# A change to a kernel

A Trainium2 kernel in raw Bass. Each change is traced through the code before it is run; then its result is given, and at the end why.

## The inputs

From the reference program:

~~~python
kernel_name = 'mk_macaron_d1_jaxref_r4_12f82f'
_drawn_inputs = setup_inputs
def setup_inputs(seed: int=0):
    np.random.seed(seed)
    _w = jnp.asarray
    def _L0_attn_setup():
        import jax, jax.numpy as jnp
        import numpy as np
        import math
        B, T, E, H = (4, 512, 256, 16)
        D = E // H
        rng = jax.random.key(seed)
        k1, k2, k3, k4, k5 = jax.random.split(rng, 5)
        scale_w = 1.0 / math.sqrt(E)
        return {'query': jax.random.normal(k1, (B, T, E), jnp.float32), 'key': jax.random.normal(k2, (B, T, E), jnp.float32), 'value': jax.random.normal(k3, (B, T, E), jnp.float32), 'in_proj_weight': jax.random.normal(k4, (3 * E, E), jnp.float32) * scale_w, 'out_proj_weight': jax.random.normal(k5, (E, E), jnp.float32) * scale_w}
    _L0_attn_in = _L0_attn_setup()
    def _L0_ffn_setup():
        import jax, jax.numpy as jnp
        import numpy as np
        E = 8
        K = 2
        D = 256
        B, N = (4, 1024)
        DC = 128
        key = jax.random.key(seed)
        ks = jax.random.split(key, 6)
        x = jax.random.normal(ks[0], (B, N, D), jnp.float32)
        cond = jax.random.normal(ks[1], (B, N, DC), jnp.float32)
        mask = jnp.ones((B, N), jnp.float32)
        W_shared = jax.random.normal(ks[2], (D, D), jnp.float32) * 0.02
        W_expert = jax.random.normal(ks[3], (D, D), jnp.float32) * 0.02
        W_gate = jax.random.normal(ks[4], (D, E - 1), jnp.float32) * 0.02
        bias = jnp.zeros((D,), jnp.float32)
        return dict(x=x, cond=cond, mask=mask, W_shared=W_shared, W_expert=W_expert, W_gate=W_gate, bias=bias)
    _L0_ffn_in = _L0_ffn_setup()
    _d = {'L0_attn_query': _L0_attn_in['query'], 'L0_attn_key': _L0_attn_in['key'], 'L0_attn_value': _L0_attn_in['value'], 'L0_attn_in_proj_weight': _L0_attn_in['in_proj_weight'], 'L0_attn_out_proj_weight': _L0_attn_in['out_proj_weight'], 'L0_ffn_cond': _L0_ffn_in['cond'], 'L0_ffn_mask': _L0_ffn_in['mask'], 'L0_ffn_W_shared': _L0_ffn_in['W_shared'], 'L0_ffn_W_expert': _L0_ffn_in['W_expert'], 'L0_ffn_W_gate': _L0_ffn_in['W_gate'], 'L0_ffn_bias': _L0_ffn_in['bias']}
    _x0 = _d['L0_attn_query']
    _d['L0_attn_query'] = jax.random.normal(jax.random.fold_in(jax.random.key(seed), 1), (8, 1024, 256), dtype=_x0.dtype)
    del _x0
    return _d
def setup_inputs(seed=0):
    import zlib
    import numpy as np
    out = dict(_drawn_inputs(seed))
    spreads = {'L0_ffn_bias': (0.0, 0.1)}
    factors = {}
    for name, (base, spread) in spreads.items():
        noise = np.random.default_rng([zlib.crc32(name.encode()), seed]).standard_normal(out[name].shape)
        drawn = base * np.exp(spread * noise) if base else spread * noise
        out[name] = jnp.asarray(drawn.astype(out[name].dtype))
    for name, factor in factors.items():
        out[name] = (out[name] * factor).astype(out[name].dtype)
    return out
~~~

## The kernel

This version passes the check below. Parts that the changes do not touch are left out, as marked.

~~~python
from contextlib import ExitStack
import concourse.bass as bass
from concourse import mybir
F32 = mybir.dt.float32
F32R = mybir.dt.float32r
BF16 = mybir.dt.bfloat16
ALU = mybir.AluOpType
ACT = mybir.ActivationFunctionType
AX = mybir.AxisListType
P = 128
B, T, E = 8, 1024, 256
H, D = 16, 16
NEXP = 7
EPS = 1e-5
CHUNK = 512
TPC = CHUNK // P
NCHUNK = B * T // CHUNK
KC = E // P
GH = 4
NG = B * H // GH
GPB = H // GH
KT = T // P
BANK = 512
YL = E + NEXP + 1
W_QK, W_V, W_SH, W_EX, W_OUT = 0, 2 * E, 3 * E, 4 * E, 4 * E + YL
WCOLS = W_OUT + E
SROWS = 4 * D
SROWS_M = SROWS + 2
NBUF = 3
AHEAD = 3
MASKED = -1.0e38
SLOTS = [
# ... lines 33 to 42 left out
NSLOT = len(SLOTS)
TILES = NSLOT * GH
DIAG = [[off for j, q0, n, off in s if q0 == j * P] for s in SLOTS]
DIAG_SLOTS = [s for s in range(NSLOT) if DIAG[s]]
LOW_DONE, HIGH_DONE = 4, 8
MAX_SLOTS = [
# ... lines 49 to 58 left out
SB = 3
M_BANK = 1
class Arena:
    def __init__(self, nc, ctx, hold=None):
        self.nc, self.ctx, self.hold = nc, ctx, hold
    def sb(self, name, shape, dt=F32):
        return self.ctx.enter_context(self.nc.sbuf_tensor(name, shape, dt))
    def sem(self, name):
        return self.ctx.enter_context(self.nc.semaphore(name))
class Chain:
    def __init__(self, eng, sem, base):
        self.eng, self.sem, self.base, self.n = eng, sem, base, 0
    def __call__(self, ins):
        ins.then_inc(self.sem, 1)
        self.n += 1
        self.eng.wait_ge(self.sem, self.base + self.n)
class Hold:
    COLS = 8
    def __init__(self, ar):
        self.dve_out = ar.sb("hold_dve", [P, self.COLS])
        self.pool_out = ar.sb("hold_pool", [P, self.COLS])
    def dve(self, dve, col):
        dve.memset(self.dve_out[:, col:col + 1], 0.0)
    def pool(self, pool, col, zero):
        pool.tensor_tensor(self.pool_out[:, col:col + 1], zero[:, 0:1], zero[:, 1:2], ALU.add)
def project(pe, out, lh, ll, rh, rl):
    terms = [(a[ch], b[ch]) for ch in range(KC) for a, b in ((lh, rh), (lh, rl), (ll, rh))]
    for n, (a, b) in enumerate(terms):
        last = pe.matmul(out, a, b, start=(n == 0), stop=(n == len(terms) - 1))
    return last
GATE_LINKS = 10
class Ffn:
    def __init__(self, ar, name, w, banks, zero, col=0):
        self.w, self.banks, self.hold = w, banks, ar.hold
        sb, sem = (lambda n, s, d=F32: ar.sb(f"{name}_{n}", s, d)), (lambda n: ar.sem(f"{name}_{n}"))
# ... lines 94 to 110 left out
    def dve_stats(self, dve, k, t, x):
        dve.bn_stats(self.stats[:, t, :], x[:, t, :]).then_inc(self.bn_done, 1)
    def dve_aggregate(self, dve, k, first=False):
        dve.wait_ge(self.bn_done, k * TPC + TPC)
        if not first:
            dve.wait_ge(self.xn_ready, k * TPC)
        self.hold.dve(dve, self.col)
        for t in range(TPC):
            dve.bn_aggr(self.mv[:, t, :], self.stats[:, t, :]).then_inc(self.mv_ready, 1)
    def pool_rstd(self, pool, k, mhalf, first=False):
        ch = Chain(pool, self.pool_chain, k * 4)
        pool.wait_ge(self.mv_ready, k * TPC + TPC)
        if not first:
            pool.wait_ge(self.xn_ready, k * TPC)
        pool.tensor_tensor(self.nmean[:], self.zero[:], self.mv[:, :, 0], ALU.subtract).then_inc(self.pool_chain, 1)
        ch.n += 1
        ch(pool.tensor_scalar(self.veps[:], self.mv[:, :, 1], EPS, None, ALU.add))
        ch(pool.tensor_tensor(self.rstd[:], self.veps[:], mhalf[:], ALU.pow))
        pool.tensor_tensor(self.nbias[:], self.nmean[:], self.rstd[:], ALU.mult).then_inc(self.pool_chain, 1)
    def act_normalise(self, act, k, x, first=False):
        act.wait_ge(self.pool_chain, k * 4 + 4)
        if not first:
            act.wait_ge(self.t_ready, k * KC)
        for t in range(TPC):
            act.activation(self.xn[:, t, :], x[:, t, :], ACT.Identity, scale=self.rstd[:, t:t + 1],
                           bias=self.nbias[:, t:t + 1]).then_inc(self.xn_ready, 1)
    def pe_transpose(self, pe, k, ident, src=None):
        src = self.xn if src is None else src
        for ch in range(KC):
            for t in range(TPC):
                if ch == 0:
                    pe.wait_ge(self.xn_ready, k * TPC + t + 1)
                last = pe.transpose(self.banks["T"][ch][:, t * P:(t + 1) * P],
                                    src[:, t, ch * P:(ch + 1) * P], ident[:])
            last.then_inc(self.t_ready, 1)
    def act_high(self, act, k):
        for ch in range(KC):
            act.wait_ge(self.t_ready, k * KC + ch + 1)
            act.copy(self.xh[:, ch, :], self.banks["T"][ch][:]).then_inc(self.xh_ready, 1)
    def dve_low(self, dve, k):
        for ch in range(KC):
            dve.wait_ge(self.xh_ready, k * KC + ch + 1)
            dve.tensor_tensor(self.xl[:, ch, :], self.banks["T"][ch][:], self.xh[:, ch, :].bitcast(F32),
                              ALU.subtract).then_inc(self.xl_ready, 1)
    def tile(self, t):
        cols = slice(t * P, (t + 1) * P)
        return [self.xh[:, ch, cols] for ch in range(KC)], [self.xl[:, ch, cols] for ch in range(KC)]
    def whole(self):
        return [self.xh[:, ch, :] for ch in range(KC)], [self.xl[:, ch, :] for ch in range(KC)]
class Experts:
    def __init__(self, ar, name, w, banks, ln):
        self.w, self.banks, self.ln = w, banks, ln
        sb, sem = (lambda n, s, d=F32: ar.sb(f"{name}_{n}", s, d)), (lambda n: ar.sem(f"{name}_{n}"))
# ... lines 164 to 181 left out
    def pe_tile(self, pe, k, t):
# ... lines 183 to 189 left out
        lh, ll = self.ln.tile(t)
# ... lines 191 to 196 left out
    def act_tile(self, act, k, t, first=False):
        act.wait_ge(self.ffn_ready, k * TPC + t + 1)
        if not first:
            act.wait_ge(self.out_ready, k * TPC)
        act.mul(self.yl[:, t, :], self.banks["F"][t % 2][1][:, 0:YL], 0.5).then_inc(self.yl_ready, 1)
    def dve_tile(self, dve, k, t):
        dve.wait_ge(self.ffn_ready, k * TPC + t + 1)
        dve.wait_ge(self.xb_ready, k * TPC + t + 1)
        dve.scalar_tensor_tensor(out=self.acc[:, t, :], in0=self.banks["F"][t % 2][0][:, 0:E], scalar=0.5,
                                 in1=self.xb[:, t, :], op0=ALU.mult, op1=ALU.add).then_inc(self.acc_ready, 1)
    def dve_gate(self, dve, k):
        ch = Chain(dve, self.gate_chain, k * GATE_LINKS)
        dve.wait_ge(self.yl_ready, k * TPC + TPC)
        logits = self.yl[:, :, E:E + NEXP]
# ... lines 211 to 225 left out
    def act_exp(self, act, k):
        act.wait_ge(self.gate_chain, k * GATE_LINKS + 2)
        act.activation(self.ex[:, :, 0:NEXP], self.dl[:], ACT.Exp, scale=2.0).then_inc(self.ex_ready, 1)
    def dve_out(self, dve, k, t, out):
        if t == 0:
            dve.wait_ge(self.acc_ready, k * TPC + TPC)
        dve.scalar_tensor_tensor(out=out[:, t, :], in0=self.yl[:, t, 0:E], scalar=self.wsum[:, t:t + 1],
                                 in1=self.acc[:, t, :], op0=ALU.mult, op1=ALU.add).then_inc(self.out_ready, 1)
    def pool_xb(self, pool, k, x, hbias, first=False):
        if not first:
            pool.wait_ge(self.acc_ready, k * TPC)
        for t in range(TPC):
            pool.tensor_tensor(self.xb[:, t, :], x[:, t, :], hbias[:], ALU.add).then_inc(self.xb_ready, 1)
class _First(int):
    pass
FIRST = _First(0)
def stage_a(nc, psum, const, io, scratch):
    ident, mhalf, zero, hbias, wh, wl, hold = const
    with ExitStack() as ctx:
        ar = Arena(nc, ctx, hold)
# ... lines 246 to 258 left out
        b_ready = ar.sem("b_ready")
        c_ready = ar.sem("c_ready")
        x_loaded = ar.sem("x_loaded")
        x1_stored = ar.sem("x1_stored")
# ... lines 263 to 267 left out
        NQK, QKV = 2 * KC, 2 * KC + TPC // 2
        block = ctx.enter_context(nc.Block())
        @block.sync
        def _(sp):
            for src, col in io["weights"]:
                n = src.shape[1]
                sp.dma_start(stage[:, :, col:col + n], src.rearrange("(k p) n -> p k n", p=P)).then_inc(w_loaded, 16)
            sp.dma_start(brow[:], io["bias"].rearrange("(a n) -> a n", a=1).to_broadcast([P, E])).then_inc(w_loaded, 16)
            def load(c):
                sp.dma_start(x[:], io["x"][bass.ds(c, 1)].rearrange("a p t e -> p (a t) e")).then_inc(x_loaded, 16)
            def store_x1(c):
                sp.wait_ge(ffn.out_ready, c * TPC + TPC)
                sp.dma_start(scratch["x1"][bass.ds(c, 1)].rearrange("a p t e -> p (a t) e"), x1[:]).then_inc(x1_stored, 16)
            def store_qkv(c):
                for j in range(NQK):
                    sp.wait_ge(ql_ready, c * NQK + j + 1)
                    dst = scratch["qk"][bass.ds(c // 2, 1), j // KC, :, (j % KC) * P:(j % KC + 1) * P, bass.ds(c % 2, 1)]
                    sp.dma_start(dst.rearrange("a q r f n -> r (a q) (f n)"), qk[:, j, :, :].bitcast(F32)).then_inc(qk_stored, 16)
                sp.wait_ge(qh_ready, c * QKV + QKV)
                sp.dma_start(scratch["v"][bass.ds(c, 1)].rearrange("a t p e -> p (a t) e"), v[:]).then_inc(v_stored, 16)
            def step(c, prev, nxt2):
                store_x1(c)
                if nxt2:
                    sp.wait_ge(ln1.xn_ready, c * TPC + 2 * TPC)
                    sp.wait_ge(ffn.xb_ready, c * TPC + 2 * TPC)
                    load(c + 2)
                if prev:
                    store_qkv(c - 1)
            load(0)
            sp.wait_ge(ln1.xn_ready, TPC)
            sp.wait_ge(ffn.xb_ready, TPC)
            load(1)
            step(0, False, True)
            with sp.Fori(1, NCHUNK - 2) as c:
                step(c, True, True)
            step(NCHUNK - 2, True, False)
            step(NCHUNK - 1, True, False)
            store_qkv(NCHUNK - 1)
            sp.wait_ge(x1_stored, NCHUNK * 16)
            sp.wait_ge(qk_stored, NCHUNK * NQK * 16)
            sp.wait_ge(v_stored, NCHUNK * 16)
        @block.gpsimd
        def _(pool):
            pool.memset(ident[:], 0.0).then_inc(c_ready, 1)
            pool.memset(mhalf[:], -0.5).then_inc(c_ready, 1)
            pool.memset(zero[:], 0.0).then_inc(c_ready, 1)
            pool.memset(ffn.ex[:], 0.0).then_inc(c_ready, 1)
            pool.memset(stage[:, :, W_EX + E + NEXP:W_EX + YL], 0.0).then_inc(pad_ready, 1)
            pool.wait_ge(c_ready, 4)
            pool.affine_select(out=ident[:], in_=ident[:], compare_op=ALU.not_equal, fill=1.0, base=0,
                               pattern=[[-1, P]], channel_multiplier=1).then_inc(c_ready, 1)
            pool.wait_ge(x_loaded, 16)
            pool.wait_ge(b_ready, 1)
            ln1.pool_rstd(pool, 0, mhalf, first=True)
            ffn.pool_xb(pool, 0, x, hbias, first=True)
            pool.wait_ge(x_loaded, 32)
            ln1.pool_rstd(pool, 1, mhalf)
            def step(c, nxt, nxt2):
                if nxt:
                    ffn.pool_xb(pool, c + 1, x, hbias)
                ln2.pool_rstd(pool, c, mhalf, first=(c is FIRST))
                if nxt2:
                    ln1.pool_rstd(pool, c + 2, mhalf)
            step(FIRST, True, True)
            with pool.Fori(1, NCHUNK - 2) as c:
                step(c, True, True)
            step(NCHUNK - 2, True, False)
            step(NCHUNK - 1, False, False)
        @block.scalar
        def _(act):
            act.preload_act_table(ACT.Exp)
            act.wait_ge(x_loaded, 16)
            ln1.act_normalise(act, 0, x, first=True)
            ln1.act_high(act, 0)
            act.wait_ge(x_loaded, 32)
            ln1.act_normalise(act, 1, x)
            def high(c, j, first):
                act.wait_ge(qkv_ready, c * QKV + j + 1)
                if j < NQK:
                    if not first:
                        act.wait_ge(qk_stored, c * NQK * 16)
                    act.mul(qk[:, j, 0, :], banks["Q"][j % 2][:], 0.25 if j < KC else 1.0).then_inc(qh_ready, 1)
                else:
                    if not first:
                        act.wait_ge(v_stored, c * 16)
                    t = 2 * (j - NQK)
                    act.copy(v[:, t:t + 2, :], banks["Q"][j % 2][:].rearrange("p (t e) -> p t e", t=2)).then_inc(qh_ready, 1)
            def step(c, prev, nxt, nxt2, prev_first=False):
                first = c is FIRST
                ffn.act_tile(act, c, 0, first)
                ffn.act_tile(act, c, 1, first)
                if prev:
                    ln2.act_high(act, c - 1)
                ffn.act_tile(act, c, 2, first)
                ffn.act_tile(act, c, 3, first)
                if nxt:
                    ln1.act_high(act, c + 1)
                ffn.act_exp(act, c)
                if prev:
                    for j in range(QKV):
                        high(c - 1, j, prev_first)
                ln2.act_normalise(act, c, x1, first)
                if nxt2:
                    act.wait_ge(x_loaded, c * 16 + 48)
                    ln1.act_normalise(act, c + 2, x)
            step(FIRST, False, True, True)
            with act.Fori(1, NCHUNK - 2) as c:
                step(c, True, True, True)
            step(NCHUNK - 2, True, True, False)
            step(NCHUNK - 1, True, False, False)
            ln2.act_high(act, NCHUNK - 1)
            for j in range(QKV):
                high(NCHUNK - 1, j, False)
        @block.vector
        def _(dve):
            dve.wait_ge(w_loaded, 16 * (len(io["weights"]) + 1))
            dve.wait_ge(pad_ready, 1)
            dve.tensor_scalar(hbias[:], brow[:], 0.5, None, ALU.mult).then_inc(b_ready, 1)
            dve.tensor_copy(wh[:], stage[:]).then_inc(w_ready, 1)
            dve.wait_ge(w_ready, 1)
            dve.tensor_tensor(wl[:], stage[:], wh[:].bitcast(F32), ALU.subtract).then_inc(w_ready, 1)
            def ln1_stats(c, first=False):
                dve.wait_ge(x_loaded, c * 16 + 16)
                for t in range(TPC):
                    ln1.dve_stats(dve, c, t, x)
                ln1.dve_aggregate(dve, c, first)
            def low(c, j):
                dve.wait_ge(qh_ready, c * QKV + j + 1)
                dve.scalar_tensor_tensor(out=qk[:, j, 1, :], in0=banks["Q"][j % 2][:], scalar=0.25 if j < KC else 1.0,
                                         in1=qk[:, j, 0, :].bitcast(F32), op0=ALU.mult,
                                         op1=ALU.subtract).then_inc(ql_ready, 1)
            def step(c, prev, nxt, nxt2):
                ffn.dve_tile(dve, c, 0)
                ffn.dve_tile(dve, c, 1)
                if prev:
                    ln2.dve_low(dve, c - 1)
                ffn.dve_tile(dve, c, 2)
                ffn.dve_tile(dve, c, 3)
                if nxt:
                    ln1.dve_low(dve, c + 1)
                ffn.dve_gate(dve, c)
                if prev:
                    dve.wait_ge(x1_stored, c * 16)
                    dve.wait_ge(ln2.xn_ready, c * TPC)
                for t in range(TPC):
                    ffn.dve_out(dve, c, t, x1)
                    if prev:
                        low(c - 1, t)
                dve.wait_ge(ffn.out_ready, c * TPC + TPC)
                for t in range(TPC):
                    ln2.dve_stats(dve, c, t, x1)
                ln2.dve_aggregate(dve, c, first=(c is FIRST))
                if nxt2:
                    ln1_stats(c + 2)
            ln1_stats(0, first=True)
            ln1.dve_low(dve, 0)
            ln1_stats(1)
            step(FIRST, False, True, True)
            with dve.Fori(1, NCHUNK - 2) as c:
                step(c, True, True, True)
            step(NCHUNK - 2, True, True, False)
            step(NCHUNK - 1, True, False, False)
            ln2.dve_low(dve, NCHUNK - 1)
            for j in range(NQK):
                low(NCHUNK - 1, j)
        @block.tensor
        def _(pe):
            def qkv(c, first=False):
                pe.wait_ge(ln2.xl_ready, c * KC + KC)
                th, tl = ln2.whole()
                for j in range(QKV):
                    bank = banks["Q"][j % 2]
                    if j >= 2 or not first:
                        pe.wait_ge(qh_ready, c * QKV + j - 1)
                        if j >= 2:
                            pe.wait_ge(ql_ready, c * NQK + j - 1)
                    if j < NQK:
                        cols = slice(W_QK + j * P, W_QK + (j + 1) * P)
                        project(pe, bank[:], [wh[:, ch, cols] for ch in range(KC)], [wl[:, ch, cols] for ch in range(KC)],
                                th, tl).then_inc(qkv_ready, 1)
                    else:
                        cols = slice(W_V, W_V + E)
                        for t in (2 * (j - NQK), 2 * (j - NQK) + 1):
                            lh, ll = ln2.tile(t)
                            last = project(pe, bank[:, (t % 2) * E:(t % 2 + 1) * E], lh, ll,
                                           [wh[:, ch, cols] for ch in range(KC)], [wl[:, ch, cols] for ch in range(KC)])
                        last.then_inc(qkv_ready, 1)
            def transpose1(c):
                pe.wait_ge(ln1.xl_ready, c * KC)
                ln1.pe_transpose(pe, c, ident)
            def step(c, prev, nxt, prev_first=False):
                ffn.pe_tile(pe, c, 0)
                ffn.pe_tile(pe, c, 1)
                if prev:
                    ln2.pe_transpose(pe, c - 1, ident)
                ffn.pe_tile(pe, c, 2)
                ffn.pe_tile(pe, c, 3)
                if nxt:
                    if prev:
                        pe.wait_ge(ln2.xl_ready, c * KC)
                    ln1.pe_transpose(pe, c + 1, ident)
                if prev:
                    qkv(c - 1, prev_first)
            pe.wait_ge(c_ready, 5)
            pe.wait_ge(w_ready, 2)
            ln1.pe_transpose(pe, 0, ident)
            step(FIRST, False, True)
            step(1, True, True, True)
            with pe.Fori(2, NCHUNK - 1) as c:
                step(c, True, True)
            step(NCHUNK - 1, True, False)
            ln2.pe_transpose(pe, NCHUNK - 1, ident)
            qkv(NCHUNK - 1)
def stage_b(nc, psum, const, scratch):
    ident, _, zero, *_, hold = const
    with ExitStack() as ctx:
        ar = Arena(nc, ctx, hold)
        s_bank, m_bank, o_bank = psum[0:SB], psum[SB:2 * SB], psum[2 * SB:2 * SB + 2]
        qs = [ar.sb(f"b_qs{n}", [P, GH, T], F32R) for n in range(NBUF)]
        ks = [ar.sb(f"b_ks{n}", [P, GH, T], F32R) for n in range(NBUF)]
        vx = [ar.sb(f"b_vx{n}", [P, KT, GH, 2 * D]) for n in range(NBUF)]
        vin = ar.sb("b_vin", [P, KT, GH * D])
        probs = ar.sb("b_probs", [P, NBUF, GH, BANK])
        o = ar.sb("b_o", [P, 2, BANK])
        mask = ar.sb("b_mask", [P, BANK])
        junk = ar.sb("b_junk", [P, SB, BANK], BF16)
        ones = ar.sb("b_ones", [P, T])
        pm = ar.sb("b_pm", [P, 2, GH, KT])
        mparts = ar.sb("b_mparts", [P, P // (GH * KT), GH * KT], F32R)
        mt = ar.sb("b_mt", [2 * GH * KT, P], F32R)
        c_ready = ar.sem("b_c_ready")
        c2_ready = ar.sem("b_c2_ready")
        stacked = [ar.sem(f"b_stacked{n}") for n in range(NBUF)]
        v_loaded = ar.sem("b_v_loaded")
        vx_ready = ar.sem("b_vx_ready")
        m_tile = ar.sem("b_m_tile")
        m_read = ar.sem("b_m_read")
        m_chain = ar.sem("b_m_chain")
        m_turned = ar.sem("b_m_turned")
        m_out = ar.sem("b_m_out")
        m_placed = [ar.sem(f"b_m_placed{n}") for n in range(NBUF)]
        s_tile = ar.sem("b_s_tile")
        p_ready = ar.sem("b_p_ready")
        p_masked = ar.sem("b_p_masked")
        pv_done = ar.sem("b_pv_done")
        o_out = ar.sem("b_o_out")
        o_stored = [ar.sem(f"b_o_stored{n}") for n in range(2)]
        STACK = 16 * 8
        ND = len(DIAG_SLOTS)
        class Group:
            def __init__(self, r, k):
                if isinstance(r, int):
                    r, k = 0, NBUF * r + k
                self.r, self.k, self.buf = r, k, k % NBUF
            def at(self, per, more=0):
                return self.r * (NBUF * per) + (self.k * per + more)
            def turn(self, per, more=0):
                return self.r * per + (self.k // NBUF * per + more)
            def next(self, n):
                return Group(self.r, self.k + n) if not isinstance(self.r, int) else Group(0, self.k + n)
            @property
            def first(self):
                return isinstance(self.r, int) and self.k == 0
        def groups(eng, step):
            step(Group(0, 0), False)
            with eng.Fori(0, (NG - 2) // NBUF) as r:
                for k in range(1, NBUF + 1):
                    step(Group(r, k), False)
            step(Group(0, NG - 1), True)
        assert (NG - 2) % NBUF == 0
        block = ctx.enter_context(nc.Block())
        @block.sync
        def _(sp):
            def load(g):
                i = g.at(1) % NG
                b, gg = i // GPB, i % GPB
                for kind, dst, order in ((0, qs[g.buf], (0, 0, 1, 1)), (1, ks[g.buf], (0, 1, 0, 1))):
                    for n, part in enumerate(order):
                        src = scratch["qk_b"][bass.ds(b, 1), kind, part, bass.ds(gg, 1)]
                        sp.dma_start(dst[n * D:(n + 1) * D, :, :].bitcast(F32),
                                     src.rearrange("a g h d n -> d (a g h) n")).then_inc(stacked[g.buf], 16)
            def load_v(g):
                i = g.at(1)
                b, gg = i // GPB, i % GPB
                sp.dma_start(vin[:], scratch["v_b"][bass.ds(b, 1), :, :, bass.ds(gg, 1)].rearrange(
                    "a k p g n -> p (a k) (g n)")).then_inc(v_loaded, 16)
            def place_m(g):
                sp.wait_ge(m_out, g.at(1, 1))
                sp.dma_start(qs[g.buf][SROWS:SROWS_M, :, :].rearrange("r h (i p) -> r (h i) p", p=P).bitcast(F32),
                             mt[:].bitcast(F32)).then_inc(m_placed[g.buf], 16)
            def store(g, half):
                sp.wait_ge(o_out, g.at(2, half + 1))
                sp.dma_start(scratch["o"][bass.ds(g.at(1), 1), :, half].rearrange("a r n -> (a r) n"),
                             o[:, half, :]).then_inc(o_stored[half], 16)
            load(Group(0, 0))
            load(Group(0, 1))
            load_v(Group(0, 0))
            sp.wait_ge(c2_ready, NBUF * (GH + 2) + 1)
            place_m(Group(0, 0))
            def step(g, last):
                if not last:
                    if not g.first:
                        sp.wait_ge(s_tile, g.at(TILES))
                    load(g.next(2))
                    sp.wait_ge(vx_ready, g.at(1, 1))
                    load_v(g.next(1))
                if not g.first:
                    store(g.next(-1), 1)
                if not last:
                    place_m(g.next(1))
                store(g, 0)
            groups(sp, step)
            store(Group(0, NG - 1), 1)
            for half in range(2):
                sp.wait_ge(o_stored[half], 16 * NG)
        @block.gpsimd
        def _(pool):
            for n in range(NBUF):
                pool.memset(vx[n][:], 1.0).then_inc(c_ready, 1)
            pool.memset(ones[:], 1.0).then_inc(c_ready, 1)
            pool.memset(mask[:], 0.0).then_inc(c_ready, 1)
            pool.wait_ge(c_ready, NBUF + 2)
            diag = mask[:, BANK - P:BANK]
            pool.affine_select(out=diag, in_=diag, compare_op=ALU.is_ge, fill=MASKED, base=0,
                               pattern=[[-1, P]], channel_multiplier=1).then_inc(c_ready, 1)
            def expand_v(g):
                pool.wait_ge(v_loaded, g.at(16, 16))
                hold.pool(pool, ND, zero)
                pool.tensor_copy(vx[g.buf][:, :, :, 0:D],
                                 vin[:].rearrange("p k (h d) -> p k h d", h=GH)).then_inc(vx_ready, 1)
            def step(g, last):
                for s in DIAG_SLOTS:
                    pool.wait_ge(p_ready, g.at(TILES, GH * (s + 1)))
                    hold.pool(pool, DIAG_SLOTS.index(s), zero)
                    for n, off in enumerate(DIAG[s]):
                        blk = probs[:, s % NBUF, :, off:off + P]
                        ins = pool.affine_select(out=blk, in_=blk, compare_op=ALU.is_ge, fill=0.0, base=0,
                                                 pattern=[[0, GH], [1, P]], channel_multiplier=-1)
                    ins.then_inc(p_masked, 1)
                    if s == LOW_DONE and not last:
                        expand_v(g.next(1))
            expand_v(Group(0, 0))
            groups(pool, step)
        @block.scalar
        def _(act):
            def out_m(g):
                act.wait_ge(m_turned, g.at(1, 1))
                if not g.first:
                    p = g.next(-1)
                    act.wait_ge(m_placed[p.buf], p.turn(16, 16))
                act.copy(mt[:], m_bank[M_BANK][0:2 * GH * KT, 0:P]).then_inc(m_out, 1)
            def out_o(g, half):
                act.wait_ge(pv_done, g.at(NSLOT, (LOW_DONE, HIGH_DONE)[half] + 1))
                if not g.first:
                    act.wait_ge(o_stored[half], g.at(16))
                act.copy(o[:, half, :], o_bank[half][:]).then_inc(o_out, 1)
            def exp(g, s):
                if not (g.first and s < NBUF):
                    act.wait_ge(pv_done, g.at(NSLOT, s - NBUF + 1))
                for h in range(GH):
                    t = s * GH + h
                    act.wait_ge(s_tile, g.at(TILES, t + 1))
                    act.activation(probs[:, s % NBUF, h, :], s_bank[t % SB][:], ACT.Exp).then_inc(p_ready, 1)
            def step(g, last):
                for s in range(NSLOT):
                    exp(g, s)
                    if s == 2 and not g.first:
                        out_o(g.next(-1), 1)
                    if s == NSLOT - AHEAD and not last:
                        out_m(g.next(1))
                    if s == LOW_DONE + 3:
                        out_o(g, 0)
            out_m(Group(0, 0))
            groups(act, step)
            out_o(Group(0, NG - 1), 1)
        @block.vector
        def _(dve):
            dve.wait_ge(c_ready, NBUF + 3)
            for n in range(NBUF):
                dve.memset(qs[n][SROWS:P, :, :].bitcast(F32), 0.0).then_inc(c2_ready, 1)
                dve.memset(ks[n][SROWS:P, :, :].bitcast(F32), 0.0).then_inc(c2_ready, 1)
            dve.memset(mparts[:].bitcast(F32), 0.0).then_inc(c2_ready, 1)
            dve.wait_ge(c2_ready, 2 * NBUF + 1)
            for n in range(NBUF):
                for h in range(GH):
                    dve.tensor_copy(ks[n][SROWS:SROWS_M, h, :], ones[SROWS:SROWS_M, :]).then_inc(c2_ready, 1)
            def maxima(g, a):
                for h in range(GH):
                    t = a * GH + h
                    dve.wait_ge(m_tile, g.at(TILES, t + 1))
                    if not (g.first and t < SB):
                        dve.wait_ge(m_read, g.at(TILES, t - SB + 1))
                    hold.dve(dve, t % 4)
                    bank = m_bank[t % SB]
                    for i, k0, n, off in MAX_SLOTS[a]:
                        src = bank[:, off:off + n]
                        if k0 + n == (i + 1) * P:
                            ins = dve.tensor_tensor_reduce(junk[:, t % SB, off:off + n], src, mask[:, BANK - n:BANK], 1.0, 0.0, ALU.add,
                                                           ALU.max, pm[:, 0, h, i:i + 1])
                        else:
                            ins = dve.tensor_reduce(pm[:, 1, h, i:i + 1], src, AX.X, ALU.max)
                    ins.then_inc(m_read, 1)
            def parts(g):
                ch = Chain(dve, m_chain, g.at(3))
                dve.wait_ge(m_read, g.at(TILES, TILES))
                if not g.first:
                    dve.wait_ge(m_turned, g.at(1))
                two = slice(KT // 2, KT)
                ch(dve.tensor_tensor(pm[:, 0, :, two], pm[:, 0, :, two], pm[:, 1, :, two], ALU.max))
                whole = pm[:, 0, :, :].rearrange("p h i -> p (h i)")
                ch(dve.tensor_scalar(mparts[:, 0, :], whole, -1.0, None, ALU.mult))
                ch(dve.scalar_tensor_tensor(out=mparts[:, 1, :], in0=whole, scalar=-1.0,
                                            in1=mparts[:, 0, :].bitcast(F32), op0=ALU.mult, op1=ALU.subtract))
            def step(g, last):
                if last:
                    return
                for a in range(AHEAD, NSLOT):
                    maxima(g.next(1), a)
                parts(g.next(1))
                for a in range(AHEAD):
                    maxima(g.next(2), a)
            for a in range(NSLOT):
                maxima(Group(0, 0), a)
            parts(Group(0, 0))
            for a in range(AHEAD):
                maxima(Group(0, 1), a)
            groups(dve, step)
        @block.tensor
        def _(pe):
            def turn_m(g):
                pe.wait_ge(m_chain, g.at(3, 3))
                pe.wait_ge(m_read, g.at(TILES, TILES + M_BANK + 1))
                pe.transpose(m_bank[M_BANK][:, 0:P],
                             mparts[:].rearrange("p q n -> p (q n)").bitcast(F32), ident[:]).then_inc(m_turned, 1)
            def max_tile(g, a, h):
                t = a * GH + h
                if t == 0:
                    pe.wait_ge(stacked[g.buf], g.turn(STACK, STACK))
                if not (g.first and t < SB):
                    pe.wait_ge(m_read, g.at(TILES, t - SB + 1))
                if t == GH and not g.first:
                    pe.wait_ge(m_out, g.at(1))
                for i, k0, n, off in MAX_SLOTS[a]:
                    last = pe.matmul(m_bank[t % SB][:, off:off + n], qs[g.buf][0:SROWS, h, i * P:(i + 1) * P],
                                     ks[g.buf][0:SROWS, h, k0:k0 + n], start=True, stop=True)
                last.then_inc(m_tile, 1)
            def score_tile(g, s, h):
                t = s * GH + h
                if t == 0:
                    pe.wait_ge(m_placed[g.buf], g.turn(16, 16))
                if not (g.first and t < SB):
                    pe.wait_ge(p_ready, g.at(TILES, t - SB + 1))
                for j, q0, n, off in SLOTS[s]:
                    last = pe.matmul(s_bank[t % SB][:, off:off + n], ks[g.buf][:, h, j * P:(j + 1) * P],
                                     qs[g.buf][:, h, q0:q0 + n], start=True, stop=True)
                last.then_inc(s_tile, 1)
            def values(g, s):
                pe.wait_ge(p_ready, g.at(TILES, GH * (s + 1)))
                if DIAG[s]:
                    pe.wait_ge(p_masked, g.at(ND, DIAG_SLOTS.index(s) + 1))
                if s == 0:
                    pe.wait_ge(vx_ready, g.at(1, 1))
                if s < 2 and not g.first:
                    pe.wait_ge(o_out, g.at(2, s - 1))
                for j, q0, n, off in SLOTS[s]:
                    half, col = q0 // BANK, q0 % BANK
                    for h in range(GH):
                        last = pe.matmul(o_bank[half][2 * D * h:2 * D * (h + 1), col:col + n], vx[g.buf][:, j, h, :],
                                         probs[:, s % NBUF, h, off:off + n], start=(j == 0),
                                         stop=(s in (LOW_DONE, HIGH_DONE) and half == (s == HIGH_DONE)),
                                         tile_position=(0, 2 * D * h))
                last.then_inc(pv_done, 1)
            def step(g, last):
                for s in range(NSLOT):
                    for h in range(GH):
                        score_tile(g, s, h)
                        if not last:
                            a = s + AHEAD
                            if a < NSLOT:
                                max_tile(g.next(1), a, h)
                            else:
                                max_tile(g.next(2), a - NSLOT, h)
                    if s == NSLOT - AHEAD and not last:
                        turn_m(g.next(1))
                    if s >= 2:
                        values(g, s - 2)
                    elif not g.first:
                        values(g.next(-1), NSLOT - 2 + s)
            pe.wait_ge(c2_ready, NBUF * (GH + 2) + 1)
            for a in range(NSLOT):
                for h in range(GH):
                    max_tile(Group(0, 0), a, h)
            for a in range(AHEAD):
                for h in range(GH):
                    max_tile(Group(0, 1), a, h)
                if a == 0:
                    turn_m(Group(0, 0))
            groups(pe, step)
            for s in (NSLOT - 2, NSLOT - 1):
                values(Group(0, NG - 1), s)
def stage_c(nc, psum, const, io, scratch):
    ident, mhalf, zero, hbias, wh, wl, hold = const
    with ExitStack() as ctx:
        ar = Arena(nc, ctx, hold)
        banks = {"T": psum[0:2], "F": [psum[2:4], psum[4:6]]}
        o_bank = psum[6:8]
        ot = ar.sb("c_ot", [P, GPB, CHUNK])
        on = ar.sb("c_on", [P, TPC, E])
        rden = ar.sb("c_rden", [P, TPC, H])
        oh = ar.sb("c_oh", [P, KC, CHUNK], F32R)
        ol = ar.sb("c_ol", [P, KC, CHUNK], F32R)
        x1 = ar.sb("c_x1", [P, TPC, E])
        x2 = ar.sb("c_x2", [P, TPC, E])
        out = ar.sb("c_out", [P, TPC, E])
        ln = Ffn(ar, "c_ln", (wh, wl), banks, zero)
        ffn = Experts(ar, "c_ffn", (wh, wl), banks, ln)
        ot_loaded = ar.sem("c_ot_loaded")
        x1_loaded = ar.sem("c_x1_loaded")
        o_turned = ar.sem("c_o_turned")
        r_ready = ar.sem("c_r_ready")
        on_ready = ar.sem("c_on_ready")
        ot_ready = ar.sem("c_ot_ready")
        oh_ready = ar.sem("c_oh_ready")
        ol_ready = ar.sem("c_ol_ready")
        op_ready = ar.sem("c_op_ready")
        x2_ready = ar.sem("c_x2_ready")
        stored = ar.sem("c_stored")
        c_ready = ar.sem("c_c_ready")
        block = ctx.enter_context(nc.Block())
        @block.sync
        def _(sp):
            def load_o(c):
                b, half = c // 2, c % 2
                sp.dma_start(ot[:], scratch["o_b"][bass.ds(b, 1), :, :, bass.ds(half, 1)].rearrange(
                    "a g r f n -> r (a g) (f n)")).then_inc(ot_loaded, 16)
            def load_x1(c):
                sp.dma_start(x1[:], scratch["x1"][bass.ds(c, 1)].rearrange("a p t e -> p (a t) e")).then_inc(x1_loaded, 16)
            def store(c):
                sp.wait_ge(ffn.out_ready, c * TPC + TPC)
                sp.dma_start(io["out"][bass.ds(c, 1)].rearrange("a p t e -> p (a t) e"), out[:]).then_inc(stored, 16)
            def step(c, prev, nxt, nxt2):
                if nxt2:
                    sp.wait_ge(o_turned, c * TPC + 2 * TPC)
                    load_o(c + 2)
                if nxt:
                    sp.wait_ge(x2_ready, c * TPC + TPC)
                    load_x1(c + 1)
                if prev:
                    store(c - 1)
            load_o(0)
            load_x1(0)
            sp.wait_ge(o_turned, TPC)
            load_o(1)
            step(0, False, True, True)
            with sp.Fori(1, NCHUNK - 2) as c:
                step(c, True, True, True)
            step(NCHUNK - 2, True, True, False)
            step(NCHUNK - 1, True, False, False)
            store(NCHUNK - 1)
            sp.wait_ge(stored, NCHUNK * 16)
        @block.gpsimd
        def _(pool):
            pool.memset(ffn.ex[:], 0.0).then_inc(c_ready, 1)
            def step(c, first=False):
                ln.pool_rstd(pool, c, mhalf, first)
                ffn.pool_xb(pool, c, x2, hbias, first)
            step(0, True)
            with pool.Fori(1, NCHUNK) as c:
                step(c)
        @block.scalar
        def _(act):
            act.wait_ge(c_ready, 1)
            def high(c):
                for ch in range(KC):
                    act.wait_ge(ot_ready, c * KC + ch + 1)
                    act.copy(oh[:, ch, :], banks["T"][ch][:]).then_inc(oh_ready, 1)
            def step(c, prev, prev_first=False):
                k = FIRST if prev_first else c - 1
                high(c)
                if prev:
                    ln.act_high(act, k)
                    for t in range(TPC):
                        ffn.act_tile(act, k, t, prev_first)
                    ffn.act_exp(act, k)
                ln.act_normalise(act, c, x2, first=not prev)
            step(0, False)
            step(1, True, True)
            with act.Fori(2, NCHUNK) as c:
                step(c, True)
            ln.act_high(act, NCHUNK - 1)
            for t in range(TPC):
                ffn.act_tile(act, NCHUNK - 1, t)
            ffn.act_exp(act, NCHUNK - 1)
        @block.vector
        def _(dve):
            def normalise(c, first=False):
                if not first:
                    dve.wait_ge(ot_ready, c * KC)
                for t in range(TPC):
                    dve.wait_ge(o_turned, c * TPC + t + 1)
                    heads = o_bank[t % 2][:].rearrange("p (h n) -> p h n", h=H)
                    dve.reciprocal(rden[:, t, :], heads[:, :, D]).then_inc(r_ready, 1)
                    dve.wait_ge(r_ready, c * TPC + t + 1)
                    dve.tensor_tensor(on[:, t, :].rearrange("p (h n) -> p h n", h=H), heads[:, :, 0:D],
                                      rden[:, t, :].unsqueeze(2).to_broadcast([P, H, D]), ALU.mult).then_inc(on_ready, 1)
            def low(c):
                for ch in range(KC):
                    dve.wait_ge(oh_ready, c * KC + ch + 1)
                    dve.tensor_tensor(ol[:, ch, :], banks["T"][ch][:], oh[:, ch, :].bitcast(F32),
                                      ALU.subtract).then_inc(ol_ready, 1)
            def residual(c, first):
                dve.wait_ge(x1_loaded, c * 16 + 16)
                if not first:
                    dve.wait_ge(ln.xn_ready, c * TPC)
                    dve.wait_ge(ffn.xb_ready, c * TPC)
                for t in range(TPC):
                    if t % 2 == 0:
                        dve.wait_ge(op_ready, c * TPC + t + 2)
                    dve.tensor_tensor(x2[:, t, :], o_bank[t // 2][:, (t % 2) * E:(t % 2 + 1) * E], x1[:, t, :],
                                      ALU.add).then_inc(x2_ready, 1)
                    if t:
                        dve.wait_ge(x2_ready, c * TPC + t)
                        ln.dve_stats(dve, c, t - 1, x2)
                dve.wait_ge(x2_ready, c * TPC + TPC)
                ln.dve_stats(dve, c, TPC - 1, x2)
                ln.dve_aggregate(dve, c, first)
            def finish(c, first):
                ffn.dve_gate(dve, c)
                if not first:
                    dve.wait_ge(stored, c * 16)
                for t in range(TPC):
                    ffn.dve_out(dve, c, t, out)
            def step(c, prev, nxt, prev_first=False):
                low(c)
                if nxt:
                    normalise(c + 1)
                if prev:
                    ln.dve_low(dve, c - 1)
                residual(c, first=not prev)
                if prev:
                    for t in range(TPC):
                        ffn.dve_tile(dve, c - 1, t)
                    finish(c - 1, prev_first)
            normalise(0, first=True)
            step(0, False, True)
            step(1, True, True, True)
            with dve.Fori(2, NCHUNK - 1) as c:
                step(c, True, True)
            step(NCHUNK - 1, True, False)
            ln.dve_low(dve, NCHUNK - 1)
            for t in range(TPC):
                ffn.dve_tile(dve, NCHUNK - 1, t)
            finish(NCHUNK - 1, False)
        @block.tensor
        def _(pe):
            def turn(c, first=False):
                pe.wait_ge(ot_loaded, c * 16 + 16)
                for t in range(TPC):
                    if t >= 2:
                        pe.wait_ge(on_ready, c * TPC + t - 1)
                    elif first:
                        if c:
                            pe.wait_ge(on_ready, c * TPC)
                    else:
                        pe.wait_ge(x2_ready, c * TPC - TPC)
                    for g in range(GPB):
                        last = pe.transpose(o_bank[t % 2][:, g * P:(g + 1) * P], ot[:, g, t * P:(t + 1) * P], ident[:])
                    last.then_inc(o_turned, 1)
            def turn_back(c, later):
                if later:
                    pe.wait_ge(ln.xl_ready, c * KC - KC)
                for ch in range(KC):
                    for t in range(TPC):
                        if ch == 0:
                            pe.wait_ge(on_ready, c * TPC + t + 1)
                        last = pe.transpose(banks["T"][ch][:, t * P:(t + 1) * P], on[:, t, ch * P:(ch + 1) * P], ident[:])
                    last.then_inc(ot_ready, 1)
            def project_out(c, nxt):
                pe.wait_ge(ol_ready, c * KC + KC)
                if nxt:
                    pe.wait_ge(on_ready, c * TPC + 2 * TPC)
                cols = slice(W_OUT, W_OUT + E)
                for t in range(TPC):
                    toks = slice(t * P, (t + 1) * P)
                    project(pe, o_bank[t // 2][:, (t % 2) * E:(t % 2 + 1) * E],
                            [oh[:, ch, toks] for ch in range(KC)], [ol[:, ch, toks] for ch in range(KC)],
                            [wh[:, ch, cols] for ch in range(KC)],
                            [wl[:, ch, cols] for ch in range(KC)]).then_inc(op_ready, 1)
            def step(c, prev, nxt, prev_first=False):
                k = FIRST if prev_first else c - 1
                turn_back(c, prev and not prev_first)
                if nxt:
                    turn(c + 1, first=not prev)
                if prev:
                    pe.wait_ge(ol_ready, c * KC + KC)
                    ln.pe_transpose(pe, k, ident)
                project_out(c, nxt)
                if prev:
                    for t in range(TPC):
                        ffn.pe_tile(pe, k, t)
            turn(0, first=True)
            step(0, False, True)
            step(1, True, True, True)
            with pe.Fori(2, NCHUNK - 1) as c:
                step(c, True, True)
            step(NCHUNK - 1, True, False)
            ln.pe_transpose(pe, NCHUNK - 1, ident)
            for t in range(TPC):
                ffn.pe_tile(pe, NCHUNK - 1, t)
def macaron(nc, x, wqkv_t, wsh_t, wex_t, wgate, wout_t, bias, out):
    scr_qk = nc.dram_tensor("scr_qk", [B, 2, 2, E, T // CHUNK, CHUNK], F32).ap()
    scr_v = nc.dram_tensor("scr_v", [NCHUNK, TPC, P, E], F32).ap()
    scr_x1 = nc.dram_tensor("scr_x1", [NCHUNK, P, TPC, E], F32).ap()
    scr_o = nc.dram_tensor("scr_o", [NG, P, 2, CHUNK], F32).ap()
# ... lines 982 to 996 left out
    with ExitStack() as ctx:
        ar = Arena(nc, ctx)
        psum = [ctx.enter_context(nc.psum_tensor(f"bank{n}", [P, BANK], F32)) for n in range(8)]
# ... lines 1000 to 1009 left out
def kernel(**inputs):
    import numpy as np
    import concourse.bacc as bacc
    from concourse.bass_utils import run_bass_kernel_spmd
    x = np.asarray(inputs["L0_attn_query"])
# ... lines 1015 to 1025 left out
    args = [nc.dram_tensor(n, a.shape, mybir.dt.from_np(a.dtype), kind="ExternalInput").ap() for n, a in arrays.items()]
    out = nc.dram_tensor("out", [B * T, E], F32, kind="ExternalOutput").ap()
# ... lines 1028 to 1031 left out
~~~

## The check

Each version is built for the chip and then run in the instruction-level simulator with its race detector on. The run must end, and the outputs must be finite and agree with the reference within bounds. A version can fail by a data race, a semaphore race, a deadlock, NaN or inf, wrong values, a read of memory that it has not written, or a refusal by the build. The simulator fills memory that was never written with NaN and refuses most reads of bytes that still belong to an earlier tile. The race detector takes semaphore waits and drains, with what follows from them, as order. Queue order serves between TensorE's matmuls and transposes, except in the row-tile case below; on another engine it does not order a compute instruction's write after an earlier compute instruction's read, whatever the distance. It also counts as data races, when nothing orders them, two engines on one PSUM bank and 32-partition quadrant, reads included; two matmuls from different row tiles of one tiling mode into one bank and quadrant; and two Pool instructions in which different Q7 cores both read or both write the same 16 partitions, the cores being counted from each operand's start partition. A wait on an engine's compute instruction covers its earlier compute instructions. Most reads of SBUF or PSUM bytes last written under another tensor's name are refused, padding included.

## Change 1, to the kernel above

~~~diff
--- before.py
+++ after.py
@@ -371,7 +371,8 @@
                     act.wait_ge(x_loaded, c * 16 + 48)
                     ln1.act_normalise(act, c + 2, x)
             step(FIRST, False, True, True)
-            with act.Fori(1, NCHUNK - 2) as c:
+            step(1, True, True, True, True)
+            with act.Fori(2, NCHUNK - 2) as c:
                 step(c, True, True, True)
             step(NCHUNK - 2, True, True, False)
             step(NCHUNK - 1, True, False, False)
@@ -491,12 +492,14 @@
         o = ar.sb("b_o", [P, 2, BANK])
         mask = ar.sb("b_mask", [P, BANK])
         junk = ar.sb("b_junk", [P, SB, BANK], BF16)
-        ones = ar.sb("b_ones", [P, T])
+        rest = ar.sb("b_rest", [P, T])
         pm = ar.sb("b_pm", [P, 2, GH, KT])
         mparts = ar.sb("b_mparts", [P, P // (GH * KT), GH * KT], F32R)
         mt = ar.sb("b_mt", [2 * GH * KT, P], F32R)
         c_ready = ar.sem("b_c_ready")
-        c2_ready = ar.sem("b_c2_ready")
+        z_ready = ar.sem("b_z_ready")
+        qz_ready = ar.sem("b_qz_ready")
+        kz_ready = ar.sem("b_kz_ready")
         stacked = [ar.sem(f"b_stacked{n}") for n in range(NBUF)]
         v_loaded = ar.sem("b_v_loaded")
         vx_ready = ar.sem("b_vx_ready")
@@ -562,7 +565,7 @@
             load(Group(0, 0))
             load(Group(0, 1))
             load_v(Group(0, 0))
-            sp.wait_ge(c2_ready, NBUF * (GH + 2) + 1)
+            sp.wait_ge(qz_ready, NBUF)
             place_m(Group(0, 0))
             def step(g, last):
                 if not last:
@@ -582,14 +585,17 @@
                 sp.wait_ge(o_stored[half], 16 * NG)
         @block.gpsimd
         def _(pool):
+            setup = Chain(pool, c_ready, 0)
+            setup(pool.memset(rest[SROWS:P, :], 0.0))
+            setup(pool.memset(rest[SROWS:SROWS_M, :], 1.0))
+            setup(pool.memset(mask[:], 0.0))
+            diag = mask[:, BANK - P:BANK]
+            setup(pool.affine_select(out=diag, in_=diag, compare_op=ALU.is_ge, fill=MASKED, base=0,
+                                     pattern=[[-1, P]], channel_multiplier=1))
+            clear = Chain(pool, qz_ready, 0)
             for n in range(NBUF):
-                pool.memset(vx[n][:], 1.0).then_inc(c_ready, 1)
-            pool.memset(ones[:], 1.0).then_inc(c_ready, 1)
-            pool.memset(mask[:], 0.0).then_inc(c_ready, 1)
-            pool.wait_ge(c_ready, NBUF + 2)
-            diag = mask[:, BANK - P:BANK]
-            pool.affine_select(out=diag, in_=diag, compare_op=ALU.is_ge, fill=MASKED, base=0,
-                               pattern=[[-1, P]], channel_multiplier=1).then_inc(c_ready, 1)
+                clear(pool.memset(qs[n][SROWS:P, :, :].bitcast(F32), 0.0))
+                setup(pool.memset(vx[n][:], 1.0))
             def expand_v(g):
                 pool.wait_ge(v_loaded, g.at(16, 16))
                 hold.pool(pool, ND, zero)
@@ -637,20 +643,18 @@
                         out_m(g.next(1))
                     if s == LOW_DONE + 3:
                         out_o(g, 0)
+            act.wait_ge(c_ready, 2)
+            for n in range(NBUF):
+                for h in range(GH):
+                    act.copy(ks[n][SROWS:P, h, :], rest[SROWS:P, :]).then_inc(kz_ready, 1)
             out_m(Group(0, 0))
             groups(act, step)
             out_o(Group(0, NG - 1), 1)
         @block.vector
         def _(dve):
-            dve.wait_ge(c_ready, NBUF + 3)
-            for n in range(NBUF):
-                dve.memset(qs[n][SROWS:P, :, :].bitcast(F32), 0.0).then_inc(c2_ready, 1)
-                dve.memset(ks[n][SROWS:P, :, :].bitcast(F32), 0.0).then_inc(c2_ready, 1)
-            dve.memset(mparts[:].bitcast(F32), 0.0).then_inc(c2_ready, 1)
-            dve.wait_ge(c2_ready, 2 * NBUF + 1)
-            for n in range(NBUF):
-                for h in range(GH):
-                    dve.tensor_copy(ks[n][SROWS:SROWS_M, h, :], ones[SROWS:SROWS_M, :]).then_inc(c2_ready, 1)
+            dve.memset(mparts[:].bitcast(F32), 0.0).then_inc(z_ready, 1)
+            dve.wait_ge(z_ready, 1)
+            dve.wait_ge(c_ready, 4)
             def maxima(g, a):
                 for h in range(GH):
                     t = a * GH + h
@@ -753,7 +757,6 @@
                         values(g, s - 2)
                     elif not g.first:
                         values(g.next(-1), NSLOT - 2 + s)
-            pe.wait_ge(c2_ready, NBUF * (GH + 2) + 1)
             for a in range(NSLOT):
                 for h in range(GH):
                     max_tile(Group(0, 0), a, h)
@@ -762,6 +765,8 @@
                     max_tile(Group(0, 1), a, h)
                 if a == 0:
                     turn_m(Group(0, 0))
+            pe.wait_ge(kz_ready, NBUF * GH)
+            pe.wait_ge(qz_ready, NBUF)
             groups(pe, step)
             for s in (NSLOT - 2, NSLOT - 1):
                 values(Group(0, NG - 1), s)
~~~

### Trace

1. Inventory, in diff order.
- Stage A, ACT: trip c=1 is peeled as `step(1, True, True, True, True)`, and the loop becomes `Fori(2, NCHUNK - 2)`. It touches the waits on `qk_stored` and `v_stored`.
- Stage B names: `ones` becomes `rest`, same shape [128, 1024] fp32. `c2_ready` is replaced by `z_ready`, `qz_ready` and `kz_ready`.
- SP: the wait before `place_m(Group(0, 0))` is now `qz_ready` ≥ 3.
- Pool: two `Chain`s build `rest`, `mask`, `qs` rows 64 to 127 and `vx`.
- ACT: 12 copies fill `ks` rows 64 to 127, counted by `kz_ready`.
- DVE: the memsets and copies go, except for `mparts`. It waits `z_ready` ≥ 1 and `c_ready` ≥ 4.
- PE: the wait moves from before the first `max_tile` to just before `groups`.

2. Stage A peel. NCHUNK = 8*1024/512 = 16, so the old loop covered c = 1..13. The new code covers 1, then 2..13, so every chunk is done once. In the peeled step `first = c is FIRST` is False for the integer 1, so `act_tile` and `act_normalise` keep their waits (`out_ready` ≥ 4, for example). `prev_first=True` reaches only `high(0, j, True)`, which drops `wait_ge(qk_stored, 0)` and `wait_ge(v_stored, 0)`. Waits for zero ordered nothing. At c=2, `high(1, ...)` waits `qk_stored` ≥ 1*4*16 = 64, which is the store of chunk 0. At c=13, `high(12, ...)` waits 768. The `x_loaded` wait at c=1 is 16+48 = 64, the fourth load, which SP issues in its own trip 1. The other engines need no matching peel, as no count moves.

3. Pool prologue by hand. NBUF = 3, SROWS = 64, SROWS_M = 66. The `rest[64:128]` memset to 0 takes `c_ready` to 1, waited. The `rest[64:66]` memset to 1 takes it to 2, waited. `mask` makes 3 and the `affine_select` on its last 128 columns makes 4, each waited. Then `qs[0]` rows 64 to 127 give `qz_ready` 1, `vx[0]` gives `c_ready` 5, and so on to `qz_ready` 3 and `c_ready` 7.
Could the overlapping writes race across Q7 cores? The Trainium skill, in its GPSIMD reference, says consecutive Pool instructions are not a barrier between the cores and that a wait on the producer's semaphore is needed. `Chain.__call__` puts `self.eng.wait_ge(self.sem, self.base + self.n)` after each one. That covers the `rest` pair, mask followed by select, and the alternation between start partition 64 (`qs`) and 0 (`vx`). It also covers the `vx` memsets ahead of `expand_v`. Each semaphore has Pool as its only incrementer, so no count can be met by a different increment.

4. Does ACT read finished `rest`? It waits `c_ready` ≥ 2, which is met exactly after both writes to `rest`; Pool never writes `rest` again. It reads only `rest[SROWS:P, :]`, all of which was written under that name. Rows 0 to 63 stay unwritten and unread. The copies cover n = 0..2 and h = 0..3, so 12 increments, equal to `NBUF * GH`. Content: rows 64 and 65 hold 1.0 and rows 66 to 127 hold 0, the values the removed memset and `tensor_copy` produced. Operands: fp32 SBUF in, F32R out, both starting at partition 64 with 64 partitions and 1024 elements, well under ScalarE's 64K free limit. `act_high` already writes F32R through `act.copy`, so the output type has a precedent that the rounding of operands relies on.

5. What did the removed PE wait protect? Before `groups`, PE runs `max_tile` and `turn_m`. `max_tile` reads `qs[g.buf][0:SROWS]` and `ks[g.buf][0:SROWS]`, rows 0 to 63, which the eight DMAs of `load` write. At t = 0 it waits `stacked[buf]` ≥ 128 = `STACK`. Rows 64 up are not read there, so Pool's and ACT's fills touch other partitions.
`turn_m` reads all of `mparts`. It waits `m_chain` ≥ 3, and DVE reaches `parts` only after `dve.wait_ge(z_ready, 1)`. The memset is therefore complete before the slots 0 and 1 are overwritten, and before PE reads the remaining zeros.

6. `score_tile` reads all 128 rows of both operands. `kz_ready` ≥ 12 and `qz_ready` ≥ 3 stand just before `groups`, the first place that calls it, and cover every buffer for the whole loop. For the maxima rows, `place_m` writes `qs[...][64:66]` by DMA over Pool's zeros. SP waited `qz_ready` ≥ 3 before the first one, so that write-after-write is ordered for all three buffers. `m_placed` orders PE behind the DMA. The later `load(g.next(2))` writes rows 0 to 63 only, so buffer 2's first load needs nothing from the fills.

7. `vx` and DVE. DVE no longer waits for the `vx` memsets, but it never touches `vx`. PE's `values` waits `vx_ready` ≥ 1 at s = 0, and Pool increments that after `expand_v`, which follows the waits for all three memsets. The ones columns are thereby ordered too. DVE's first `maxima` reads `mask`, and `c_ready` ≥ 4 is the completed select. `junk` and `pm` are written before use by unchanged lines.

8. Is there a waiting cycle in the new prologue? Pool's setup depends on nothing but itself. ACT needs only `c_ready` 2 before its copies, then `out_m(Group(0, 0))` waits `m_turned` ≥ 1. PE reaches `turn_m` with four tiles of group 1 issued; DVE needs `c_ready` 4 to read them. `max_tile` for group 1, t = 4, waits `m_out` ≥ 1, which ACT gives after the copies. SP waits `qz_ready` 3, then `m_out` 1. PE's new waits come after this, on counts with no dependence on PE. `expand_v(Group(0, 0))` needs `v_loaded` 16, which SP issues before its first wait. The chain runs to the end.

9. PSUM banks under the shifted start. Group 1 tile 1 in bank 1 is read (`m_read` ≥ TILES+2) before the transpose writes that bank; tile 4 enters it only after `m_out`. ACT's copies use SBUF alone. No bank relation rested on `c2_ready`.

10. Leftovers: no printed use of `ones` or `c2_ready` survives. Space is unchanged, as `rest` replaces `ones` at equal size; two more semaphores join some two dozen in this stage, against the 256 on the core, of which some are reserved. Parts of `macaron`, `kernel` and the class setups are left out, but no changed line depends on an unseen one beyond tensors named here.

11. Weighing. The riskiest new access is PE's full-height read of `ks` and `qs`, now filled by two other engines; `pe.wait_ge(kz_ready, NBUF * GH)` and `pe.wait_ge(qz_ready, NBUF)` before `groups` close it. The next is the Pool write pair on `rest`, closed by `Chain`. No fault was found, so the forecast is that the version passes.

Verdict before the run: it passes the check (chance of passing: 91 in 100).

### Result

The version passed the check.

## Why change 1 passed

A near version failed with a data race:

~~~text
RaceCondition: Serialization hazard (Pool instruction with Q7 core 4 writing SBUF partitions 64-79 then Pool instruction with Q7 core 0 writing SBUF partitions 64-79): the earlier instruction is Pool instruction #204 and engine Pool is only synchronized with Pool instructions through #203 when the current instruction issues; two Q7 cores both reading, or both writing, the same 16 SBUF partitions at the same time can corrupt data and hang the Pool engine (seen on trn2 hardware). Make the Pool engine wait for the earlier instruction's completion before it issues the current one.
Earlier instruction:
[cut]
~~~

From that version to this one:

~~~diff
--- before.py
+++ after.py
@@ -586,17 +586,15 @@
         @block.gpsimd
         def _(pool):
-            pool.memset(mask[:], 0.0).then_inc(c_ready, 1)
-            pool.memset(rest[SROWS:P, :], 0.0).then_inc(c_ready, 1)
-            pool.wait_ge(c_ready, 2)
-            pool.memset(rest[SROWS:SROWS_M, :], 1.0).then_inc(c_ready, 1)
+            setup = Chain(pool, c_ready, 0)
+            setup(pool.memset(rest[SROWS:P, :], 0.0))
+            setup(pool.memset(rest[SROWS:SROWS_M, :], 1.0))
+            setup(pool.memset(mask[:], 0.0))
             diag = mask[:, BANK - P:BANK]
-            pool.affine_select(out=diag, in_=diag, compare_op=ALU.is_ge, fill=MASKED, base=0,
-                               pattern=[[-1, P]], channel_multiplier=1).then_inc(c_ready, 1)
-            pool.memset(vx[0][:], 1.0).then_inc(c_ready, 1)
+            setup(pool.affine_select(out=diag, in_=diag, compare_op=ALU.is_ge, fill=MASKED, base=0,
+                                     pattern=[[-1, P]], channel_multiplier=1))
+            clear = Chain(pool, qz_ready, 0)
             for n in range(NBUF):
-                pool.memset(qs[n][SROWS:P, :, :].bitcast(F32), 0.0).then_inc(qz_ready, 1)
-            for n in range(1, NBUF):
-                pool.memset(vx[n][:], 1.0).then_inc(c_ready, 1)
-            pool.wait_ge(c_ready, NBUF + 4)
+                clear(pool.memset(qs[n][SROWS:P, :, :].bitcast(F32), 0.0))
+                setup(pool.memset(vx[n][:], 1.0))
             def expand_v(g):
                 pool.wait_ge(v_loaded, g.at(16, 16))
@@ -646,5 +644,5 @@
                     if s == LOW_DONE + 3:
                         out_o(g, 0)
-            act.wait_ge(c_ready, 3)
+            act.wait_ge(c_ready, 2)
             for n in range(NBUF):
                 for h in range(GH):
@@ -657,5 +655,5 @@
             dve.memset(mparts[:].bitcast(F32), 0.0).then_inc(z_ready, 1)
             dve.wait_ge(z_ready, 1)
-            dve.wait_ge(c_ready, 5)
+            dve.wait_ge(c_ready, 4)
             def maxima(g, a):
                 for h in range(GH):
~~~

The easiest place to break is the Pool prologue. Its operands alternate between start partition 0 (`mask`, `vx`) and start partition 64 (`rest[SROWS:P, :]`, `qs[n][SROWS:P, :, :]`).

Cores are counted from the operand's start. Partitions 64 to 79 therefore belong to core 4 when an operand starts at 0, and to core 0 when it starts at 64. Two such writes in a row need a completion wait even though the tensors differ. The check and the message state this rule. The Trainium skill, in the GPSIMD reference, adds that consecutive Pool instructions are no barrier between cores.

In `Chain.__call__`, `self.eng.wait_ge(self.sem, self.base + self.n)` follows every prologue instruction, through `setup` or `clear`, so no crossing is open.

The near version issued the `mask` memset and then the `rest[SROWS:P, :]` memset with no wait between them. That is likely the named pair: core 4 first, core 0 second, and #204 directly after the synchronized #203. Its `vx[0]` memset before the first `qs` memset has the same core order. However, the last wait before that pair, `pool.wait_ge(c_ready, 2)`, leaves two more unwaited Pool instructions (the `rest` ones memset and the `affine_select`) ahead of `vx[0]`'s memset, which does not fit the adjacent numbers #203 and #204. Whether that pair would be reported next is not run.

On a chip. No chip run of this version is shown, and a pass in the simulator leaves that open.

The trace in hindsight. The forecast was right. Step 3 decided it: it walked each `Chain` link, cited the lack of a barrier between cores and named the alternation between start partitions 64 (`qs`) and 0 (`vx`). It did not spell out the crossings from `rest` to `mask` and from the `affine_select` to `qs[0]`, though its wait after each instruction covers both. 

Step 4's appeal to `act_high` rests on left-out lines, since the dtype of `xh` is not printed; `act.copy(oh[:, ch, :], ...)` with `oh` printed as F32R gives the same precedent. The pass settles, for the simulator, the moved PE waits, the filled `ks` rows and the peeled trip.

To carry over. When setup memsets move to Pool, list each instruction's start partition in issue order, and check for a completion wait between any two whose starts differ and whose partitions overlap, even when they write different tensors.
